# A change to a kernel

A Trainium2 kernel in raw Bass. Each change is traced through the code before it is run; then its result is given, and at the end why.

## The inputs

From the reference program:

~~~python
kernel_name = 'mk_metaformer_d4_conv_nhwc256_r4_3f35fd'
~~~

The reference program's inputs, by name, type and shape:

~~~text
x: float32 [4, 32, 32, 64]
L0_conv_W_in: float32 [256, 64]
L0_conv_conv_w: float32 [128, 1, 4]
L0_conv_conv_b: float32 [128]
L0_conv_W_out: float32 [64, 128]
L0_ffn_Wg: float32 [64, 8]
L0_ffn_bg: float32 [8]
L0_ffn_W1: float32 [8, 64, 256]
L0_ffn_b1: float32 [8, 256]
L0_ffn_W2: float32 [8, 256, 64]
L0_ffn_b2: float32 [8, 64]
L1_conv_rhs: float32 [3, 3, 64, 64]
L1_ffn_Wr: float32 [64, 8]
L1_ffn_br: float32 [8]
L1_ffn_W1: float32 [8, 64, 128]
L1_ffn_b1: float32 [8, 128]
L1_ffn_W2: float32 [8, 128, 64]
L1_ffn_b2: float32 [8, 64]
L1_ffn_gamma: float32 [64]
L1_ffn_beta: float32 [64]
L2_conv_w1: float32 [64, 4]
L2_conv_b1: float32 [4]
L2_conv_w2: float32 [4, 64]
L2_conv_b2: float32 [64]
L2_ffn_W_gat: float32 [64, 16]
L2_ffn_att_src: float32 [4, 4]
L2_ffn_att_dst: float32 [4, 4]
L2_ffn_b_gat: float32 [16]
L2_ffn_ln_gamma: float32 [16]
L2_ffn_ln_beta: float32 [16]
L2_ffn_W1: float32 [4, 64, 128]
L2_ffn_b1: float32 [4, 128]
L2_ffn_W2: float32 [4, 128, 64]
L2_ffn_b2: float32 [4, 64]
L2_ffn_edge_index: int32 [2, 262144]
L3_conv_h: float32 [8]
L3_ffn_router_w: float32 [8, 64]
L3_ffn_w1: float32 [8, 682, 64]
L3_ffn_w2: float32 [8, 64, 682]
L3_ffn_w3: float32 [8, 682, 64]
~~~

## The kernel

This version passes the check below. Parts that the changes do not touch are left out, as marked.

~~~python
from contextlib import ExitStack
import concourse.bass as bass
from concourse import mybir
F32 = mybir.dt.float32
BF16 = mybir.dt.bfloat16
F16 = mybir.dt.float16
I32 = mybir.dt.int32
U32 = mybir.dt.uint32
ALU = mybir.AluOpType
ACT = mybir.ActivationFunctionType
AX = mybir.AxisListType
RMAX = bass.bass_isa.ReduceOp.max
P = 128
B, H, W, C = 4, 32, 32, 64
NT = W
GT = 4
NG = NT // GT
L = H * W
GN = GT * P
DI = 2 * C
TAPS = 4
XW = (NT + TAPS - 1) * P
L0F = (8, 128, 2)
L1F = (8, 128, 1)
L2F = (4, 128, 1)
L3F = (8, 114, 6)
MOES = [L0F, L1F, L2F, L3F]
CHUNK0 = [NG * sum(e * f for e, _, f in MOES[:m]) for m in range(5)]
UNIT0 = [NG * sum(e for e, _, _ in MOES[:m]) for m in range(5)]
HEADS, HK = 4, 4
N_EDGES = 262144
NODES = B * H * W
EPP = N_EDGES // P
TOP = 8
SEG = 256
NSEG = EPP // SEG
NEAR_ROUNDS = 5
NEAR_LIST = NSEG * NEAR_ROUNDS * TOP
BLK = TOP
NBLK = EPP // BLK
SHORT_BLOCKS = 24
SURE_BLOCKS = 20
SHORT_ROUNDS = SHORT_BLOCKS // NG
FQ = 64
FARB = 16
FAR_STEPS = EPP // FARB
FAR_PER_BLOCK = 2 * (FAR_STEPS // (2 * SURE_BLOCKS))
FAR_FIRST = FAR_STEPS - SURE_BLOCKS * FAR_PER_BLOCK
EDGE_STEPS = 14
SRCW = 2 * HEADS + HEADS * HK
DSTW = 2 * HEADS
MSG = HEADS * HK + HEADS
PAD = W + 2
CAPACITY = -(-NODES * 5 // (4 * 8))
QMAX = 127.0
ROUND = 1.5 * 2.0 ** 23
FT = 8
X_SCALE, W_SCALE = 32.0, 64.0
UNSCALE = 1.0 / (X_SCALE * W_SCALE)
UP3H = 8 * 684
UP3 = 2 * UP3H + 36
DN3 = 8 * 6 * C
UP_PIECES, DN_PIECES = 6, 2
PIECE, DN_PIECE = UP3 // UP_PIECES, DN3 // DN_PIECES
PIECES = UP_PIECES + DN_PIECES
LAG = 3
KEEP_AT, TURN_AT = 9, 10
H_SCALE = 1.0 / 8
DN_UNSCALE = 1.0 / (H_SCALE * W_SCALE)
class Steps:
    def __init__(self, eng, sem):
        self.eng, self.sem, self.at, self.i, self.per, self.first = eng, sem, 0, None, 0, 0
    def __call__(self, ins):
        ins.then_inc(self.sem, 1)
        self.at += 1
        self.eng.wait_ge(self.sem, self.at if self.i is None else self.i * self.per + self.at)
    def enter(self, i, per):
        self.i, self.per, self.first = i, per, self.at
    def leave(self, times):
        assert self.at - self.first == self.per, (self.at - self.first, self.per)
        self.at = self.first + times * self.per
        self.i = None
def settle(eng, sem):
    eng.sem_inc(sem, 1)
def run_blocks(eng, total, block, beside=None):
    with eng.Fori(0, SURE_BLOCKS // 2) as pair:
        for half in range(2):
            block(pair * 2 + half, pair, half)
            if beside:
                beside(pair * 2 + half)
    for b in range(SURE_BLOCKS, SHORT_BLOCKS):
        with eng.If(total > b):
            block(b, b // 2, b % 2)
    with eng.If(total > SHORT_BLOCKS):
        with eng.Fori(SHORT_BLOCKS // 2, NBLK // 2) as pair:
            for half in range(2):
                block(pair * 2 + half, pair, half)
def build_program(nc, a, out, upto=99):
    ctx = ExitStack()
    def sb(name, shape, dt=F32):
        return ctx.enter_context(nc.sbuf_tensor(name, shape, dt))
    def sem(name):
        return ctx.enter_context(nc.semaphore(name))
    with ctx:
        X = sb("X", [P, NT, C])
        XC = sb("XC", [P, NT, C])
        Y = sb("Y", [P, NT, C])
        SQ = sb("SQ", [P, NT, C])
        ACC = sb("ACC", [P, NT, C])
        yT = sb("yT", [P, NT * P], F16)
        yg = sb("yg", [P, 2, GT, 2, C], F16)
        ygf = sb("ygf", [P, 2, GT, C])
        hS = sb("hS", [P, 12, GN])
        arena = sb("arena", [P, 12288])
        keys = sb("keys", [P, EPP + 2 * BLK])
        sil = sb("sil", [P, 3, GN])
        comb = sb("comb", [P, 2, GT, C])
        ident = sb("ident", [P, P])
        identb = sb("identb", [P, P], BF16)
        identh = sb("identh", [P, P], F16)
        ones = sb("ones", [P, P])
        blk32 = sb("blk32", [P, B])
        iotaP = sb("iotaP", [P, P])
        iotaW = sb("iotaW", [P, W])
        lnsum = sb("lnsum", [P, NT])
        lnneg = sb("lnneg", [P, NT])
        lnvar = sb("lnvar", [P, NT])
        lnsd = sb("lnsd", [P, NT])
        rstd = sb("rstd", [P, NT])
        logit = sb("logit", [P, NT, 16])
        gate = sb("gate", [P, NT, 8])
        gex = sb("gex", [P, NT, 8])
        gsum = sb("gsum", [P, 4, NT])
        gst = sb("gst", [P, GT * 8])
        gTs = sb("gTs", [GT * 8, P])
        small = sb("small", [P, 256])
        w0in = sb("w0in", [P, 2, 2 * DI], F16)
        w0out = sb("w0out", [DI, C])
        c0w = sb("c0w", [DI, TAPS])
        c0b = sb("c0b", [DI, 1])
        gw1 = sb("gw1", [C, 8])
        gwp = {m: sb(f"gwp{m}", [P, 2, n], F16) for m, n in ((0, 8), (2, 16), (3, 8))}
        gb = [sb(f"gb{m}", [P, 16]) for m in range(4)]
        up = [sb(f"up{m}", [P, 2, e * f * k], F16) for m, (e, k, f) in enumerate(MOES[:3])]
        ub = [sb(f"ub{m}", [P, e * f]) for m, (e, k, f) in enumerate(MOES[:3])]
        dn = [sb(f"dn{m}", [k, e * f, C]) for m, (e, k, f) in enumerate(MOES[:3])]
        dn3 = sb("dn3", [P, DN3 // C, 2 * C], F16)
        db = [sb(f"db{m}", [GT * 8, GT, C]) for m in range(3)]
        rhsq = sb("rhsq", [P, 6, C], BF16)
        seg = sb("seg", [P, SEG])
        best = sb("best", [P, NEAR_ROUNDS * TOP])
        srow = sb("srow", [P, C])
        gam1 = sb("gam1", [P, C])
        bet1 = sb("bet1", [P, C])
        se1 = sb("se1", [C, 4])
        se1b = sb("se1b", [4, 1])
        se2 = sb("se2", [4, C])
        se2b = sb("se2b", [P, C])
        att = sb("att", [P, 2, 16])
        gatv = sb("gatv", [P, 3, 16])
        hb = sb("hb", [P, 2, FT])
        rc = sb("rc", [P, C])
        rcp = sb("rcp", [P, 2, C], F16)
        rh = sb("rh", [P, P])
        twoid = sb("twoid", [P, C])
        lastsel = sb("lastsel", [P, P])
        halfsel = sb("halfsel", [FQ, 2, P])
        zerob = sb("zerob", [P, P], BF16)
        iotaQ = sb("iotaQ", [P, FQ, FARB], BF16)
        farhi = sb("farhi", [P, EPP], BF16)
        farlo = sb("farlo", [P, EPP], BF16)
        segcnt = sb("segcnt", [P, NSEG])
        counts = sb("counts", [P, 2, 2])
        plan = sb("plan", [P, 4], I32)
        fardst = sb("fardst", [P, NT])
        esrc = arena[:, 0:EPP].bitcast(I32)
        edst = arena[:, EPP:2 * EPP].bitcast(I32)
        isnear, nodebits = Y[:].rearrange("p t c -> p (t c)"), SQ[:].rearrange("p t c -> p (t c)").bitcast(I32)
        farhot = Y[:].rearrange("p t c -> p (t c)").bitcast(BF16).rearrange("p (s k q c) -> p s k q c", s=2, k=2, q=FQ)
        farcnt = Y[0:FQ].rearrange("p t c -> p (t c)")[:, 0:FQ]
        xbuf = arena[:, 0:XW]
        zs = arena[:, XW:XW + NT * P]
        spread = arena[:, 0:2 * BLK * W * MSG].rearrange("p (s c w m) -> p s c w m", s=2, c=BLK, w=W)
        onehot = arena[:, 10240:10240 + 2 * BLK * P].rearrange("p (s c q) -> p s c q", s=2, c=BLK)
        up3 = arena[:, 0:UP3].bitcast(F16).rearrange("p (k n) -> p k n", k=2)
        nearlist = sil[:].rearrange("p a n -> p (a n)")[:, 512:512 + NEAR_LIST]
        shortlist = sil[:].rearrange("p a n -> p (a n)")[:, 832:832 + SHORT_BLOCKS * BLK]
        outs = farlo[:].bitcast(F32).rearrange("p (s n) -> p s n", s=2)
        hid = farhi[:].bitcast(F32).rearrange("p (s n) -> p s n", s=2)
        hidp = hS[:].rearrange("p a n -> p (a n)").bitcast(F16).rearrange("p (a k n) -> p a k n", a=12, k=2)
        stage_up, at = [], XW + NT * P
        for e, k, f in MOES[:3]:
            stage_up.append(arena[:, at:at + e * k * f])
            at += e * k * f
        assert at <= 12288
        sil_flat = sil[:].rearrange("p a n -> p (a n)")
        stage_w0 = sil_flat[:, 0:2 * DI]
        stage_gw = {m: sil_flat[:, o:o + n] for m, o, n in ((0, 256, 8), (2, 264, 16), (3, 280, 8))}
        cu = hS[:, 0:2, :]
        csu = hS[:, 2:4, :]
        cy = hS[:, 4:6, :]
        qg = hS[:, 0:1, :].rearrange("p a n -> p (a n)").bitcast(BF16).rearrange("p (s t d c) -> p s t d c", s=2, t=GT, d=2)
        qf = hS[:, 1, :].rearrange("p (s t c) -> p s t c", s=2, t=GT)
        wqf = hS[0:C, 2:4, :].rearrange("p a n -> p (a n)")[:, 0:576]
        wqb = hS[0:C, 9:12, :].rearrange("p a n -> p (a n)")[:, 600:600 + 288].bitcast(BF16)
        qpad = hS[:, 2:11, :].rearrange("p a n -> p (a n)").bitcast(BF16)[:, 0:2 * PAD * P].rearrange(
            "p (k x n) -> p k x n", k=2, x=PAD)
        rq = hS[0:C, 9:12, :].rearrange("p a n -> p (a n)")
        maskH = hS[:, 0:2, :].rearrange("p a n -> p (a n)").rearrange("p (t q) -> p t q", t=FT)
        maskC = hS[:, 2:3, :].rearrange("p a n -> p (a n)").rearrange("p (t q) -> p t q", t=FT)
        piece = hS[:, 3:12, :].rearrange("p a n -> p (a n)")[:, 0:2 * PIECE].rearrange("p (s n) -> p s n", s=2)
        hn = hS[:, 0, :].rearrange("p (t k) -> p t k", t=NT)
        stab = hS[:, 1:3, :].rearrange("p a n -> p (a n)")[:, 0:NT * SRCW].rearrange("p (t k) -> p t k", t=NT)
        dtab = hS[:, 3, 0:NT * DSTW].rearrange("p (t k) -> p t k", t=NT)
        gsrc = hS[:, 4, 0:2 * BLK * SRCW].rearrange("p (s c k) -> p s c k", s=2, c=BLK)
        gdst = hS[:, 5, 0:2 * BLK * DSTW].rearrange("p (s c k) -> p s c k", s=2, c=BLK)
        em = hS[:, 6, 0:2 * BLK * MSG].rearrange("p (s c k) -> p s c k", s=2, c=BLK)
        ei = hS[:, 7, 0:2 * 3 * BLK].bitcast(I32).rearrange("p (s k c) -> p s k c", s=2, k=3)
        epart = hS[:, 7, 128:128 + 3 * BLK].bitcast(I32).rearrange("p (k c) -> p k c", k=3)
        ef = hS[:, 8, 0:3 * BLK].rearrange("p (k c) -> p k c", k=3)
        ew = hS[:, 8, 64:64 + BLK * HEADS].rearrange("p (c k) -> p c k", c=BLK)
        av = hS[:, 11, 0:4 * NT * HEADS].rearrange("p (k t h) -> p k t h", k=4, t=NT)
        aggr = hS[:, 9:11, :].rearrange("p a n -> p (a n)")[:, 0:NT * MSG].rearrange("p (t k) -> p t k", t=NT)
        ps = [ctx.enter_context(nc.psum_tensor(f"ps{n}", [P, 512], F32)) for n in range(8)]
        src_rows = nc.dram_tensor("src_rows", [NODES, SRCW], F32, kind="Internal").ap()
        dst_rows = nc.dram_tensor("dst_rows", [NODES, DSTW], F32, kind="Internal").ap()
        x_in = sem("x_in")
        edges_in = sem("edges_in")
        w0_in = sem("w0_in")
        w_in = sem("w_in")
        masks_in = sem("masks_in")
        piece_in = [sem(f"piece_in{h}") for h in range(2)]
        piece_cut = sem("piece_cut")
        weights_cut = sem("weights_cut")
        edges_left = sem("edges_left")
        tables_out = sem("tables_out")
        stored = sem("stored")
        pool_const = sem("pool_const")
        carried = sem("carried")
        dve_step = sem("dve_step")
        act_step = sem("act_step")
        pool_step = sem("pool_step")
        ask_act, act_done = sem("ask_act"), sem("act_done")
        ask_pe, pe_done = sem("ask_pe"), sem("pe_done")
        ask_pool, pool_done = sem("ask_pool"), sem("pool_done")
        group_made = sem("group_made")
        group_turned = sem("group_turned")
        turned_copied = sem("turned_copied")
        turned_used = sem("turned_used")
        product_read = sem("product_read")
        xz_copied = sem("xz_copied")
        conv_made = sem("conv_made")
        conv_silu = sem("conv_silu")
        conv_gated = sem("conv_gated")
        conv_out = sem("conv_out")
        conv_added = sem("conv_added")
        hid_full = sem("hid_full")
        hid_act = sem("hid_act")
        hid_made = sem("hid_made")
        high_done = sem("high_done")
        low_done = [sem(f"low_done{h}") for h in range(2)]
        out_kept = sem("out_kept")
        out_turned = sem("out_turned")
        sil_done = sem("sil_done")
        down_done = sem("down_done")
        comb_done = sem("comb_done")
        gate_staged = sem("gate_staged")
# ... lines 268 to 293 left out
        W_LOADS = 46
        POOL_CONSTS = 17
        PE_EDGES = 14
# ... lines 297 to 310 left out
            def load(dst, src):
                n_w[0] += 16
                sp.dma_start(dst, src).then_inc(w_in, 16)
            def rows(v):
                return v.partition_broadcast(P)
            def load_twice(dst, src):
                load(dst[0:C], src)
                load(dst[C:P], src)
# ... lines 319 to 372 left out
        def _(v):
# ... lines 374 to 376 left out
            def ask(who, ins):
                ins.then_inc(asks[who][0], 1)
                asked[who] += 1
            def answer(who):
                v.wait_ge(asks[who][1], asked[who])
            def bc(ap, shape):
                return ap.to_broadcast(shape)
# ... lines 384 to 391 left out
            def layer_norm(src, eps):
                st(v.tensor_reduce(lnsum[:], src[:], AX.X, ALU.add))
                st(v.tensor_scalar(lnneg[:], lnsum[:], -1.0 / C, None, ALU.mult))
                ask("act", v.tensor_tensor(XC[:], src[:], bc(lnneg[:].unsqueeze(2), [P, NT, C]), ALU.add))
                answer("act")
                st(v.tensor_reduce(lnvar[:], SQ[:], AX.X, ALU.add))
                ask("act", v.tensor_scalar(lnvar[:], lnvar[:], 1.0 / C, eps, ALU.mult, ALU.add))
                answer("act")
                st(v.reciprocal(rstd[:], lnsd[:]))
            def normalised(dst):
                st(v.tensor_tensor(dst[:], XC[:], bc(rstd[:].unsqueeze(2), [P, NT, C]), ALU.mult))
# ... lines 403 to 416 left out
            def group_norm(g, half):
                st(v.scalar_tensor_tensor(ygf[:, half], XC[:, bass.ds(g * GT, GT), :], X_SCALE,
                                          bc(rstd[:, bass.ds(g * GT, GT)].unsqueeze(2), [P, GT, C]), ALU.mult, ALU.mult))
                cut_group(half)
            def cut_group(half):
                st(v.tensor_copy(yg[:, half, :, 0], ygf[:, half]))
                v.tensor_tensor(yg[:, half, :, 1], ygf[:, half], yg[:, half, :, 0], ALU.subtract).then_inc(group_made, 1)
            def read_logits(width, bias, dst):
                def read(g, half, n):
                    o = ps[2 + half][:, 0:GT * width].rearrange("p (t k) -> p t k", t=GT)
                    d = dst[:, bass.ds(g * GT, GT), 0:width]
                    if bias is None:
                        v.tensor_scalar(d, o, UNSCALE, None, ALU.mult).then_inc(product_read, 1)
                    else:
                        v.scalar_tensor_tensor(d, o, UNSCALE, bc(bias.unsqueeze(1), [P, GT, width]), ALU.mult, ALU.add).then_inc(product_read, 1)
                return read, 0
# ... lines 433 to 452 left out
            def softmax_row():
                lg, mx, sm, rec = logit[:, 0, 0:8], gsum[:, 0, 0:1], gsum[:, 1, 0:1], gsum[:, 2, 0:1]
                st(v.tensor_reduce(mx, lg, AX.X, ALU.max))
                ask("act", v.tensor_scalar(gex[:, 0, 0:8], lg, mx, None, ALU.subtract))
                answer("act")
                st(v.tensor_reduce(sm, gex[:, 0, 0:8], AX.X, ALU.add))
                st(v.reciprocal(rec, sm))
                st(v.tensor_scalar(lg, gex[:, 0, 0:8], rec, None, ALU.mult))
            def image_means():
                ask("pe", v.tensor_reduce(SQ[:, 0, :], Y[:].rearrange("p t c -> p c t"), AX.X, ALU.add))
                answer("pe")
            def round_clip(dst, src, scale, tmp):
                st(v.tensor_scalar(tmp, src, scale, ROUND, ALU.mult, ALU.add))
                st(v.tensor_scalar(tmp, tmp, ROUND, QMAX, ALU.subtract, ALU.min))
                return v.tensor_scalar(dst, tmp if len(dst.shape) == len(tmp.shape) else
                                       bc(tmp.unsqueeze(2), list(dst.shape)), -QMAX, None, ALU.max)
            def sort_round(source, r):
                b = best[:, r * TOP:(r + 1) * TOP]
                settle(v, carried)
                st(v.max(b, source))
                settle(v, carried)
                st(v.match_replace(source, b, source, 0.0))
            def sort_segment(g, e):
                if e == 0:
                    st(v.tensor_copy(seg[:], keys[:, bass.ds(g * SEG, SEG)]))
                if e < NEAR_ROUNDS:
                    sort_round(seg[:], e)
                if e == NEAR_ROUNDS:
                    st(v.tensor_copy(nearlist[:, bass.ds(g * (NEAR_ROUNDS * TOP), NEAR_ROUNDS * TOP)], best[:]))
            def sort_list(g, e):
                if e < SHORT_ROUNDS:
                    sort_round(nearlist, e)
                if e == SHORT_ROUNDS:
                    st(v.tensor_copy(shortlist[:, bass.ds(g * (SHORT_ROUNDS * TOP), SHORT_ROUNDS * TOP)],
                                     best[:, 0:SHORT_ROUNDS * TOP]))
            def experts(m, T, beside=None, beside_steps=0):
                E, KH, FC = MOES[m]
# ... lines 490 to 501 left out
                    def combine(e):
                        u = g * E + (e + UNIT0[m])
                        v.wait_ge(down_done, u + 3)
                        v.tensor_tensor(comb[:, e % 2], ps[4 + e % 2][:, 0:GT * C].rearrange("p (t c) -> p t c", t=GT),
                                        bc(gst[:].rearrange("p (t e) -> p t e", t=GT)[:, :, e:e + 1], [P, GT, C]),
                                        ALU.mult).then_inc(comb_done, 1)
                        v.wait_ge(comb_done, u + 3)
                        st(v.tensor_tensor(tg, tg, comb[:, e % 2], ALU.add))
# ... lines 510 to 514 left out
            def experts3():
                E, KH, FC = L3F
# ... lines 517 to 521 left out
                    def whole(k):
                        n = g * (E * FC) + k
                        v.wait_ge(sil_done, n + 3)
                        v.wait_ge(low_done[k % 2], g * (E * FC // 2) + (k // 2 + 1))
                        v.scalar_tensor_tensor(hid[:, k % 2], ps[3 + k % 3][:, :], UNSCALE * H_SCALE,
                                               sil[:, k % 3, :], ALU.mult, ALU.mult).then_inc(hid_made, 1)
                    def low(k):
                        slot = hidp[:, k % (2 * FC)]
                        v.wait_ge(high_done, g * (E * FC) + (k + 3))
                        v.tensor_tensor(slot[:, 1], hid[:, k % 2], slot[:, 0], ALU.subtract).then_inc(low_done[0], 1)
                    def combine(e):
                        v.wait_ge(out_turned, g * E + (e + 3))
                        v.tensor_tensor(comb[:, e % 2], ps[7][:, 0:GT * C].rearrange("p (t c) -> p t c", t=GT),
                                        bc(gst[:].rearrange("p (t e) -> p t e", t=GT)[:, :, e:e + 1], [P, GT, C]),
                                        ALU.mult).then_inc(comb_done, 1)
                        v.wait_ge(comb_done, g * E + (e + UNIT0[3] + 3))
                        st(v.tensor_tensor(xg, xg, comb[:, e % 2], ALU.add))
# ... lines 539 to 574 left out
            def read_nothing(g, half, n):
                pass
# ... lines 577 to 751 left out
                def cut_keys(b, half, es):
                    kb = keys[:, bass.ds(b * BLK, BLK)]
                    es(v.tensor_scalar(ei[:, half, 0], kb, -1.0, 0.0, ALU.add, ALU.max))
                    es(v.tensor_scalar(ei[:, half, 1], ei[:, half, 0], NODES - 1, None, ALU.bitwise_and))
                    v.tensor_scalar(ei[:, half, 2], ei[:, half, 0], 12, None, ALU.logical_shift_right).then_inc(idx_ready, 1)
                def count_far(i, n):
                    v.wait_ge(far_counted, i + (n + 1))
                    for k, part in enumerate((farhi, farlo)):
                        v.tensor_tensor(farhot[:, n % 2, k], iotaQ[:],
                                        bc(part[:, bass.ds(i * FARB + n * FARB, FARB)].unsqueeze(1), [P, FQ, FARB]),
                                        ALU.is_equal).then_inc(far_made, 1)
# ... lines 763 to 800 left out
                def count_beside(b):
                    for n in range(FAR_PER_BLOCK):
                        count_far(b * FAR_PER_BLOCK, FAR_FIRST + n)
# ... lines 804 to 885 left out
                def copy_group(g, half):
                    st(v.tensor_scalar(ygf[:, half], ACC[:, bass.ds(g * GT, GT), :], X_SCALE, None, ALU.mult))
                    cut_group(half)
                def add_group(g, half, n):
                    xg = X[:, bass.ds(g * GT, GT), :]
                    v.scalar_tensor_tensor(xg, ps[2 + half][:, 0:GT * C].rearrange("p (t c) -> p t c", t=GT), UNSCALE, xg,
                                           ALU.mult, ALU.add).then_inc(product_read, 1)
# ... lines 893 to 902 left out
        def _(s):
            done = [0]
            def asked():
                done[0] += 1
                s.wait_ge(ask_act, done[0])
            def layer_norm():
                asked()
                s.activation(SQ[:], XC[:], ACT.Square).then_inc(act_done, 1)
                asked()
                s.activation(lnsd[:], lnvar[:], ACT.Sqrt).then_inc(act_done, 1)
            def exp_gates(n_tiles, E):
                asked()
                s.activation(gex[:, 0:n_tiles, 0:E], gex[:, 0:n_tiles, 0:E], ACT.Exp).then_inc(act_done, 1)
            def turn_groups(stage, after=None):
                with s.Fori(0, NG // 2) as it:
                    for half in range(2):
                        n = it * 2 + half + NG * stage
                        s.wait_ge(group_turned, n + 3)
                        s.activation(yT[:, bass.ds((it * 2 + half) * GN, GN)], ps[half][:, 0:GN // 2].bitcast(F16),
                                     ACT.Copy).then_inc(turned_copied, 1)
                        if after:
                            after(it * 2 + half, half)
            def experts(m):
                E, KH, FC = MOES[m]
# ... lines 927 to 940 left out
            def experts3():
                E, KH, FC = L3F
                with s.Fori(0, NG) as g:
                    def high(k):
                        e = k // FC
                        s.wait_ge(hid_made, g * (E * FC) + (k + 4))
                        if k % FC == 0:
                            s.wait_ge(down_done, g * E + (e + UNIT0[3] + 1))
                        s.activation(hidp[:, k % (2 * FC), 0], hid[:, k % 2], ACT.Copy).then_inc(high_done, 1)
                    def keep(e):
                        s.wait_ge(down_done, g * E + (e + UNIT0[3] + 3))
                        s.wait_ge(out_turned, g * E + (e + 1))
                        s.activation(outs[:, e % 2], ps[6][:, :], ACT.Copy).then_inc(out_kept, 1)
                    for k in range(E * FC):
# ... lines 955 to 958 left out
                        if k:
                            high(k - 1)
                        if k >= KEEP_AT and (k - KEEP_AT) % FC == 0:
                            keep((k - KEEP_AT) // FC)
                    high(E * FC - 1)
                    keep(E - 1)
            layer_norm()
            s.wait_ge(w0_in, 80)
            def copy_xz(g, half):
                s.wait_ge(turned_used, g + 3)
                s.activation(xbuf[:, bass.ds(g * GN + (TAPS - 1) * P, GN)], ps[4 + half][:, :], ACT.Copy, scale=UNSCALE).then_inc(xz_copied, 1)
                s.activation(zs[:, bass.ds(g * GN, GN)], ps[6 + half][:, :], ACT.Silu, scale=UNSCALE).then_inc(xz_copied, 1)
# ... lines 971 to 1030 left out
        def _(t):
# ... lines 1032 to 1044 left out
            def logits(w, width, base):
                def product(g, half, n):
                    t.wait_ge(product_read, g + (base + 1))
                    settle(t, carried)
                    for j in range(GT):
                        for k in range(2):
                            ins = t.matmul(ps[2 + half][:, j * width:(j + 1) * width], yT[:, bass.ds(g * GN + j * P, P)],
                                           w[:, k], start=(k == 0), stop=(k == 1))
                    ins.then_inc(turned_used, 1)
                return product
            def experts3():
                E, KH, FC = L3F
# ... lines 1057 to 1059 left out
                with t.Fori(0, NG) as g:
                    x = yT[:, bass.ds(g * GN, GN)]
                    def project_up(k):
                        t.wait_ge(hid_made, g * (E * FC) + (k + 1))
                        settle(t, carried)
                        for q in range(2):
                            for part in range(2):
                                at = q * UP3H + k * KH
                                ins = t.matmul(ps[3 * q + k % 3][:, :], up3[:, part, at:at + P], x,
                                               start=(part == 0), stop=(part == 1))
                        ins.then_inc(hid_full, 1)
                    def project_down(k):
                        e, f = k // FC, k % FC
                        t.wait_ge(low_done[k % 2], g * (E * FC // 2) + (k // 2 + 2))
                        if f == 0:
                            t.wait_ge(out_kept, g * E + (e + 2))
                        for part in range(2):
                            ins = t.matmul(ps[6][:, :], dn3[:, k], hidp[:, k % (2 * FC), part],
                                           start=(f == 0 and part == 0), stop=(f == FC - 1 and part == 1))
                        if f == FC - 1:
                            ins.then_inc(down_done, 1)
                    def turn(e):
                        t.wait_ge(out_kept, g * E + (e + 3))
                        t.wait_ge(comb_done, g * E + (e + UNIT0[3] + 2))
                        for j in range(GT):
                            ins = t.matmul(ps[7][:, j * C:(j + 1) * C], outs[:, e % 2, j * P:(j + 1) * P], twoid[:],
                                           start=True, stop=True)
                        ins.then_inc(out_turned, 1)
                    for k in range(E * FC):
                        project_up(k)
                        if k >= LAG:
                            project_down(k - LAG)
                        if k >= TURN_AT and (k - TURN_AT) % FC == 0:
                            turn((k - TURN_AT) // FC)
                    for k in range(E * FC - LAG, E * FC):
                        project_down(k)
                    turn(E - 1)
            def experts(m, stage, reads, ups):
                E, KH, FC = MOES[m]
# ... lines 1099 to 1102 left out
                    def project_up(e):
                        for f in range(FC):
                            k = e * FC + f
                            n = g * (E * FC) + (k + CHUNK0[m])
                            t.wait_ge(hid_act, n + 1)
                            settle(t, carried)
                            for q, w in enumerate(ups):
                                for part in range(2):
                                    ins = t.matmul(ps[2 * q + k % 2][0:KH, :], w[:, part, k * KH:(k + 1) * KH], x,
                                                   start=(part == 0), stop=(part == 1))
                            ins.then_inc(hid_full, 1)
                    def project_down(e):
                        u = g * E + (e + UNIT0[m])
                        t.wait_ge(hid_act, g * (E * FC) + ((e + 1) * FC + CHUNK0[m] + 2))
                        t.wait_ge(comb_done, u + 1)
                        for j in range(GT):
                            for f in range(FC):
                                ins = t.matmul(ps[4 + e % 2][:, j * C:(j + 1) * C],
                                               hS[0:KH, (e % 2) * FC + f, j * P:(j + 1) * P],
                                               dn[m][:, e * FC + f, :], start=(f == 0), stop=(f == FC - 1))
                        ins.then_inc(down_done, 1)
                    def turn_gates():
                        t.wait_ge(gate_staged, g + NG * m + 1)
                        t.wait_ge(gate_copied, g + NG * m + 1)
                        t.transpose(ps[6][0:GT * 8, 0:P], gst[:], ident[:]).then_inc(gate_turned, 1)
                    def bias():
                        t.wait_ge(gate_copied, g + NG * m + 2)
                        t.wait_ge(bias_read, g + NG * m + 1)
                        t.matmul(ps[7][:, 0:GT * C], gTs[:], db[m][:].rearrange("p t c -> p (t c)"), start=True,
                                 stop=True).then_inc(bias_done, 1)
# ... lines 1133 to 1142 left out
            def ask():
                asked[0] += 1
                t.wait_ge(ask_pe, asked[0])
# ... lines 1146 to 1148 left out
            def project_xz(g, half, n):
                t.wait_ge(xz_copied, g * 2 + 2)
                for bank in range(2):
                    for part in range(2):
                        ins = t.matmul(ps[4 + 2 * bank + half][:, :], w0in[:, part, bank * DI:(bank + 1) * DI],
                                       yT[:, bass.ds(g * GN, GN)], start=(part == 0), stop=(part == 1))
                ins.then_inc(turned_used, 1)
# ... lines 1156 to 1170 left out
            def no_product(g, half, n):
                t.sem_inc(turned_used, 1)
# ... lines 1173 to 1234 left out
                def add_block(b, pair, half):
                    for c in range(BLK):
                        t.wait_ge(spread_made, b * (2 * BLK) + 2 * (c + 1))
                        for k in range(2):
                            ins = t.matmul(ps[6 + k][:, 0:16 * MSG], onehot[:, half, c],
                                           spread[:, half, c, k * 16:(k + 1) * 16, :].rearrange("p w m -> p (w m)"),
                                           start=False, stop=False, skip_group_check=True)
                    ins.then_inc(block_added, 1)
                def count_far(i, n):
                    t.wait_ge(far_made, i * 2 + 2 * (n + 1))
                    settle(t, carried)
                    for c in range(FARB):
                        ins = t.matmul(ps[5][0:FQ, 0:FQ], farhot[:, n % 2, 0, :, c], farhot[:, n % 2, 1, :, c],
                                       start=False, stop=False, skip_group_check=True)
                    ins.then_inc(far_counted, 1)
                def count_beside(b):
                    for n in range(FAR_PER_BLOCK):
                        count_far(b * FAR_PER_BLOCK, FAR_FIRST + n)
# ... lines 1253 to 1277 left out
        def _(q):
# ... lines 1279 to 1282 left out
            def const(ins):
                ins.then_inc(pool_const, 1)
                cst[0] += 1
                q.wait_ge(pool_const, cst[0])
# ... lines 1287 to 1310 left out
            def cut(parts, whole):
                for ins in (lambda: q.tensor_scalar(whole, whole, W_SCALE, None, ALU.mult),
                            lambda: q.tensor_copy(parts[:, 0], whole),
                            lambda: q.tensor_tensor(parts[:, 1], whole, parts[:, 0], ALU.subtract)):
                    ins().then_inc(pool_step, 1)
                    cuts[0] += 1
                    q.wait_ge(pool_step, cuts[0])
# ... lines 1318 to 1333 left out
                def gather_block(b, pair, half):
                    q.wait_ge(idx_ready, b + 1)
                    q.wait_ge(rows_used, b + 1)
                    settle(q, carried)
                    for c in range(BLK):
                        q.indirect_dma_start(gsrc[:, half, c], None, src_rows,
                                             bass.IndirectOffsetOnAxis(ap=ei[:, half, 1, c:c + 1].bitcast(U32), axis=0)).then_inc(src_in[half], 16)
                        q.indirect_dma_start(gdst[:, half, c], None, dst_rows,
                                             bass.IndirectOffsetOnAxis(ap=ei[:, half, 2, c:c + 1].bitcast(U32), axis=0)).then_inc(dst_in[half], 16)
# ... lines 1343 to 1355 left out
            if upto >= 10:
                E, KH, FC = L3F
# ... lines 1358 to 1362 left out
_UPTO = 99
def kernel(**inputs):
# ... lines 1365 to 1369 left out
    def give(name, v):
        v = np.ascontiguousarray(v)
        arrays[f"in_{name}"] = v
        aps[name] = nc.dram_tensor(f"in_{name}", v.shape, mybir.dt.from_np(v.dtype), kind="ExternalInput").ap()
# ... lines 1374 to 1381 left out
    def ups(w, k, f):
        e, c, h = w.shape
        r = np.zeros((c, e, k * f), w.dtype)
        r[:, :, 0:h] = w.transpose(1, 0, 2)
        return r.reshape(c, e * k * f)
    def downs(w, k, f):
        e, h, c = w.shape
        r = np.zeros((e, k * f, c), w.dtype)
        r[:, 0:h, :] = w
        return r.reshape(e * f, k, c).transpose(1, 0, 2)
# ... lines 1392 to 1436 left out
    out = nc.dram_tensor("out_x", (P, NT, C), F32, kind="ExternalOutput").ap()
# ... lines 1438 to 1441 left out
~~~

## The check

Each version is built for the chip and then run in the instruction-level simulator with its race detector on. The run must end, and the outputs must be finite and agree with the reference within bounds. A version can fail by a data race, a semaphore race, a deadlock, NaN or inf, wrong values, a read of memory that it has not written, or a refusal by the build. The simulator fills memory that was never written with NaN and refuses most reads of bytes that still belong to an earlier tile.

## Change 1, to the kernel above

~~~diff
--- before.py
+++ after.py
@@ -63,8 +63,8 @@
 UP_PIECES, DN_PIECES = 6, 2
 PIECE, DN_PIECE = UP3 // UP_PIECES, DN3 // DN_PIECES
 PIECES = UP_PIECES + DN_PIECES
-LAG = 3
-KEEP_AT, TURN_AT = 9, 10
+LAG = 5
+KEEP_AT, TURN_AT = 11, 12
 H_SCALE = 1.0 / 8
 DN_UNSCALE = 1.0 / (H_SCALE * W_SCALE)
 class Steps:
~~~

### Trace

1. Hunk, constants. `LAG = 3` becomes 5: it sets where PE issues `project_down` in `experts3` (ps6, `hidp` slots, `low_done`, `out_kept`, `down_done`). `KEEP_AT` 9 becomes 11: it sets where ACT issues `keep` (`outs`, ps6, `out_kept`). `TURN_AT` 10 becomes 12: it sets where PE issues `turn` (`outs`, ps7, `out_turned`, `comb_done`). No size, view or bank changes. Parts of the Vector and Scalar `experts3` are left out, so where Vector places `combine` is not visible.

2. LAG on PE. `L3F = (8, 114, 6)` gives E=8, FC=6 and 48 chunks. In the loop `project_down(k - LAG)` runs from k=5 with chunk 0 to k=47 with chunk 42. The tail `range(E * FC - LAG, E * FC)` does 43..47. All 48 chunks are issued once and in order, so the ps6 start/stop flags still bracket each expert.

3. Are `hidp` slots overwritten now that reads come later? There are 12 slots, `k % (2 * FC)`. ACT `high(12)` rewrites slot 0 after `s.wait_ge(down_done, g * E + (e + UNIT0[3] + 1))`, with e=2, so +3. `keep(0)` also waits +3 before reading expert 0's product, so +3 stands for expert 0 finished. PE completes that at chunk 5, issued at k=10. `project_up(10)` waits `hid_made` 11, and `high(k)` waits k+4 for its own `whole`, so 11 means `whole(7)`, well before `high(12)`. The overwrite is ordered and this wait makes no cycle.

4. ps6 handover. At PE k=11 comes `project_down(6)`, f=0, e=1, waiting `out_kept` g*8+3, which is `keep(0)`. ACT issues `keep(0)` at k=11, after `high(10)`. `high(10)` needs `whole(10)`, which needs `sil_done` for chunk 10 and the low part of chunk 8. Neither needs `project_down(6)`, because `project_up(11)` precedes it on PE. The two moved together, and the printed waits show no cycle.

5. Count of `keep`. k=11,17,...,47 gives (k-11)/6 = 0..6, and `keep(E - 1)` adds 7. That is eight, complete. At k=47 `keep(6)` needs chunk 41, which PE issues at k=46; closed.

6. Count of `turn`. The condition is `k >= TURN_AT and (k - TURN_AT) % FC == 0` with k up to 47. With 10, the trips are k=10,16,...,46, e=0..6, and the final `turn(E - 1)` makes eight. With 12, the trips are k=12,18,24,30,36,42, e=0..5. The next would be k=48, outside `range(48)`. After the loop only `turn(E - 1)`, e=7, follows. Is `turn(6)` issued anywhere else? The PE body is printed whole after the loop: `project_down` for 43..47, then `turn(E - 1)`. `turn(6)` is gone.

7. Values in group 0. `combine(e)` waits `out_turned` e+3, and `keep(e)` waits e+1 for reuse of a two-slot `outs`, so `out_turned` starts at 2 (the seeding line is left out; the +3 for the first turn fits it). After turns 0..5 it stands at 8. `combine(5)` waits 8 and passes. `combine(6)` waits 9.

8. PE then reaches `turn(7)`. It waits `out_kept` 10: `keep(6)` needs `out_turned` 7 and `keep(7)` needs 8, both met, so that wait passes. It then waits `t.wait_ge(comb_done, g * E + (e + UNIT0[3] + 2))`, which is UNIT0[3]+9. `combine(e)` waits UNIT0[3]+e+3 right after its own increment, so +9 is the value after `combine(6)`. `combine(6)` waits `out_turned` 9, and only `turn(7)` could supply it. Each waits for the other.

9. Could the unseen Vector placement avoid this? If Vector also skipped `combine(6)`, `comb_done` would stop at +8, still short of the +9 of `turn(7)`, and `combine(7)` would wait for `out_turned` 10. In either placement PE is stuck on `turn(7)` in the first group.

10. Anything sooner? `turn(0)` at PE k=12 needs `keep(0)`, placed on ACT at k=11; `project_up(12)` needs `whole(9)`. ps7 remains guarded by `comb_done` and `out_turned`, and `outs` by the `out_turned` wait in `keep`. No unordered access arises before the stall, since late issue only waits longer on the same counts.

11. Weighing. The LAG and KEEP_AT moves close. The TURN_AT move drops expert 6's turn, and the counted semaphores turn that into a circular wait between PE and Vector on every schedule, before any wrong sum could be stored. The forecast is a hang in the first group of the last expert layer.

Verdict before the run: it deadlocks (chance of passing: 2 in 100).

### Result

The version deadlocked.

~~~text
DeadlockException: Deadlock detected!
simulate(): machine quiescent with 23 timeline(s) still parked — deadlock:
  Core 0: DVE waits for PE, PE waits for DVE.
  The program has branches, so an instruction said to be still to come may never run.
  Core 0: DVE is stuck at I-3261 (TensorTensor, kernel.py:534): out_turned (Sem141) is 8 and must be >= 9. PE I-6612 (Matmult, kernel.py:1085) adds 1 on each pass of its loop, and PE is stuck in that loop at I-7117; 6 more instructions would add to it.
  Core 0: PE is stuck at I-7117 (Matmult, kernel.py:1085): comb_done (Sem144) is 168 and must be >= 169. DVE I-2944 (TensorTensor, kernel.py:534) adds 1 on each pass of its loop, and DVE is stuck in that loop at I-3261; 7 more instructions would add to it.
  Core 0: SP is stuck at I-137 (DMACopy, kernel.py:370): stored (Sem111) is 0 and must b
~~~

## Trying a fix

Steps 6 to 8 found it: `TURN_AT = 12` drops `turn(6)`. With UNIT0[3]=160, PE's 168 against 169 is `turn(7)` lacking `combine(6)`, and DVE's 8 against 9 is `combine(6)` lacking `turn(6)`. A repair must issue it before the tail; `TURN_AT = 11` fits k=47.

~~~diff
--- before.py
+++ after.py
@@ -65,5 +65,5 @@
 PIECES = UP_PIECES + DN_PIECES
 LAG = 5
-KEEP_AT, TURN_AT = 11, 12
+KEEP_AT, TURN_AT = 11, 11
 H_SCALE = 1.0 / 8
 DN_UNSCALE = 1.0 / (H_SCALE * W_SCALE)
~~~

Turns now fall at k=11,17,...,47, seven in all, and the tail adds the eighth. `project_down(6 * e + 6)` just before each already waits for the same `out_kept` count, so the earlier turn adds no keep wait. Its `comb_done` wait is for the previous expert's combine, which must not depend on the next `project_up`. Vector's placement is left out, but it likely still precedes that point, as it did with 10. That leaves modest risk. Chance of passing: 91 in 100.

The patched version passed the check.

The run confirms that 5, 11 and 11 end with correct values in the simulator; the patched version was not run on a chip. The patch cures the fault and gives up one chunk of the turn's shift. `LAG` 5 and `KEEP_AT` 11 were not tested alone. "A repair must issue it before the tail" says too much: the printed waits require it before `turn(E - 1)`. A `turn(E - 2)` after the loop, ahead of `turn(E - 1)`, is another place; it was not run. The forecast guessed at Vector's placement.

## Why change 1 failed

The rule comes from the code: only `turn(E - 1)` follows the loop, so the guard has to fire for experts 0..E-2. The last of these fires at `TURN_AT` + 36, which has to stay within 47, so `TURN_AT` can be at most 11. Before the change, 10 fired up to 46. A chip would hang too: the Trainium skill's page on debugging hangs names unsatisfiable semaphore waits as a cause.

The trace in hindsight. Step 6 decided it, by counting the trips of the `turn` guard; step 8 gave the circular wait. Step 7 inferred that `out_turned` starts at 2 because the seeding line is left out; the message's value after six turns agrees. Step 9 hedged over the unseen placement of `combine`; the message shows Vector waiting in `combine(6)`, so the hedge was not needed. Steps 3 to 5 closed the `LAG` and `KEEP_AT` moves from the printed waits. The first run stopped in the first group; the patched version keeps both moves and passes, which bears those steps out.

To carry over. When a software-pipelined loop's offset moves, list the guard's firing trips against the loop bound and add the calls after the loop: every unit must be issued exactly once. Here a unit left out kept waits counted from it from ever being met; a unit issued twice could let such waits pass too early.
